# Reordering the end of the second graph layer: the token scatter queue on GpSimd, its completion counts, and the interleaving of tail work with the final block's matmuls

A Trainium2 kernel in raw Bass, reviewed for correctness before it was run.

## The reference

~~~python
import numpy as np
import jax
import jax.numpy as jnp
def _softmax(x, axis=-1):
    return jax.nn.softmax(x, axis=axis)
def _gelu(x):
    return jax.nn.gelu(x, approximate=True)
def _silu(x):
    return jax.nn.silu(x)
def _sigmoid(x):
    return jax.nn.sigmoid(x)
def _layernorm(x, axis=-1, eps=1e-05):
    m = jnp.mean(x, axis=axis, keepdims=True)
    v = jnp.var(x, axis=axis, keepdims=True)
    return (x - m) / jnp.sqrt(v + eps)
def _scatter_add(tgt, idx, src, axis=0):
    return tgt.at[idx].add(src)
def _segment_sum(src, seg, n):
    return jax.ops.segment_sum(src, seg, n)
kernel_name = 'mk_adj_ffn_d2_adj_r2_1c24be'
def setup_inputs(seed: int=0):
    np.random.seed(seed)
    _w = jnp.asarray
    def _rec_inputs():
        import jax
        import jax.numpy as jnp
        _gk = jax.random.key(seed)
        x = -0.0005207 + 1.001 * jax.random.normal(jax.random.fold_in(_gk, 1), (4096, 128), jnp.float32)
        _a = jax.random.bernoulli(jax.random.fold_in(_gk, 2), 0.000488281, (4096, 4096))
        _a = jnp.logical_or(_a, jnp.swapaxes(_a, -1, -2))
        _a = jnp.logical_or(_a, jnp.eye(4096, dtype=bool))
        _af = _a.astype(jnp.float32)
        _af = _af * jax.random.uniform(jax.random.fold_in(_gk, 3), (4096, 4096), jnp.float32, 0.05, 1)
        adj = _af
        return (x, adj)
    x, adj = _rec_inputs()
    def _L0_gnn_setup():
        import jax, jax.numpy as jnp
        import numpy as np
        THRESH = 1e-06
        EPS = 1e-08
        LN_EPS = 1e-05
        def _layer(h, M, W_in, b_in, W_out, b_out, W_self, b_self, gamma, beta):
            A = M / (jnp.sum(M, axis=0, keepdims=True) + EPS)
            mask = A > THRESH
            W = jnp.where(mask, A, 0.0)
            T = h @ W_in + b_in
            weighted_sum = jnp.einsum('ji,jd->id', W, T)
            weight_sum = jnp.sum(W, axis=0)
            has_edge = jnp.any(mask, axis=0)
            agg = jnp.where(has_edge[:, None], weighted_sum / (weight_sum[:, None] + EPS), T)
            agg = agg @ W_out + b_out
            out = agg + (h @ W_self + b_self)
            mu = jnp.mean(out, axis=-1, keepdims=True)
            var = jnp.mean(jnp.square(out - mu), axis=-1, keepdims=True)
            out = (out - mu) * jax.lax.rsqrt(var + LN_EPS) * gamma + beta
            return out
        key = jax.random.key(seed)
        ks = jax.random.split(key, 16)
        N, D_IN, D_H, D_OUT = (4096, 128, 256, 128)
        s = 0.05
        return {'node_features': jax.random.normal(ks[0], (N, D_IN), jnp.float32), 'mobility_matrix': jax.random.uniform(ks[1], (N, N), jnp.float32), 'W_in1': jax.random.normal(ks[2], (D_IN, D_H)) * s, 'b_in1': jnp.zeros((D_H,)), 'W_out1': jax.random.normal(ks[3], (D_H, D_H)) * s, 'b_out1': jnp.zeros((D_H,)), 'W_self1': jax.random.normal(ks[4], (D_IN, D_H)) * s, 'b_self1': jnp.zeros((D_H,)), 'g1': jnp.ones((D_H,)), 'be1': jnp.zeros((D_H,)), 'W_in2': jax.random.normal(ks[5], (D_H, D_OUT)) * s, 'b_in2': jnp.zeros((D_OUT,)), 'W_out2': jax.random.normal(ks[6], (D_OUT, D_OUT)) * s, 'b_out2': jnp.zeros((D_OUT,)), 'W_self2': jax.random.normal(ks[7], (D_H, D_OUT)) * s, 'b_self2': jnp.zeros((D_OUT,)), 'g2': jnp.ones((D_OUT,)), 'be2': jnp.zeros((D_OUT,))}
    _L0_gnn_all = _L0_gnn_setup()
    _L0_gnn_in = {k: v for k, v in _L0_gnn_all.items() if k in ('W_in1', 'b_in1', 'W_out1', 'b_out1', 'W_self1', 'b_self1', 'g1', 'be1', 'W_in2', 'b_in2', 'W_out2', 'b_out2', 'W_self2', 'b_self2', 'g2', 'be2')}
    del _L0_gnn_all
    def _L0_ffn_setup():
        import math
        import jax, jax.numpy as jnp
        import numpy as np
        CAPACITY_FACTOR = 1.25
        key = jax.random.key(seed)
        ks = jax.random.split(key, 5)
        B, L, D, F, E = (8, 4096, 128, 512, 8)
        h = jax.random.normal(ks[0], (B, L, D), dtype=jnp.float32)
        gate_w = jax.random.normal(ks[1], (D, E), dtype=jnp.float32) * 0.02
        gate_b = jnp.zeros((E,), dtype=jnp.float32)
        w1 = jax.random.normal(ks[2], (E, D, F), dtype=jnp.float32) * (1.0 / math.sqrt(D))
        b1 = jnp.zeros((E, F), dtype=jnp.float32)
        w2 = jax.random.normal(ks[3], (E, F, D), dtype=jnp.float32) * (1.0 / math.sqrt(F))
        b2 = jnp.zeros((E, D), dtype=jnp.float32)
        return {'h': h, 'gate_w': gate_w, 'gate_b': gate_b, 'w1': w1, 'b1': b1, 'w2': w2, 'b2': b2}
    _L0_ffn_all = _L0_ffn_setup()
    _L0_ffn_in = {k: v for k, v in _L0_ffn_all.items() if k in ('gate_w', 'gate_b', 'w1', 'b1', 'w2', 'b2')}
    del _L0_ffn_all
    def _L1_gnn_setup():
        import jax, jax.numpy as jnp
        import numpy as np
        N = 5000
        F = 128
        key = jax.random.key(seed)
        k1, k2 = jax.random.split(key)
        x = jax.random.normal(k1, (N, F), dtype=jnp.float32)
        A = jax.random.uniform(k2, (N, N), dtype=jnp.float32)
        W = jnp.ones((F,), dtype=jnp.float32)
        return {'input': x, 'A': A, 'W': W}
    _L1_gnn_all = _L1_gnn_setup()
    _L1_gnn_in = {k: v for k, v in _L1_gnn_all.items() if k in ('W',)}
    del _L1_gnn_all
    def _L1_ffn_setup():
        import jax, jax.numpy as jnp
        import numpy as np
        B, T, IN_DIM = (64, 128, 128)
        HID, OUT_DIM = (256, 128)
        N_LAYERS, N_EXPERTS, N_SHARED = (2, 16, 1)
        key = jax.random.key(seed)
        ks = jax.random.split(key, 10)
        s = 0.02
        x = jax.random.normal(ks[0], (B, T, IN_DIM), dtype=jnp.float32)
        route_id = jax.random.randint(ks[1], (B,), 0, N_EXPERTS)
        Wi = jax.random.normal(ks[2], (HID, IN_DIM), dtype=jnp.float32) * s
        bi = jnp.zeros((HID,), dtype=jnp.float32)
        Wr = jax.random.normal(ks[3], (N_LAYERS, N_EXPERTS, HID, HID), dtype=jnp.float32) * s
        br = jax.random.normal(ks[4], (N_LAYERS, N_EXPERTS, HID), dtype=jnp.float32) * s
        Ws = jax.random.normal(ks[5], (N_LAYERS, N_SHARED, HID, HID), dtype=jnp.float32) * s
        bs = jax.random.normal(ks[6], (N_LAYERS, N_SHARED, HID), dtype=jnp.float32) * s
        Wo = jax.random.normal(ks[7], (OUT_DIM, HID), dtype=jnp.float32) * s
        bo = jnp.zeros((OUT_DIM,), dtype=jnp.float32)
        return {'x': x, 'route_id': route_id, 'Wi': Wi, 'bi': bi, 'Wr': Wr, 'br': br, 'Ws': Ws, 'bs': bs, 'Wo': Wo, 'bo': bo}
    _L1_ffn_all = _L1_ffn_setup()
    _L1_ffn_in = {k: v for k, v in _L1_ffn_all.items() if k in ('route_id', 'Wi', 'bi', 'Wr', 'br', 'Ws', 'bs', 'Wo', 'bo')}
    del _L1_ffn_all
    return {'x': x, 'adj': adj, 'L0_gnn_W_in1': _L0_gnn_in['W_in1'], 'L0_gnn_b_in1': _L0_gnn_in['b_in1'], 'L0_gnn_W_out1': _L0_gnn_in['W_out1'], 'L0_gnn_b_out1': _L0_gnn_in['b_out1'], 'L0_gnn_W_self1': _L0_gnn_in['W_self1'], 'L0_gnn_b_self1': _L0_gnn_in['b_self1'], 'L0_gnn_g1': _L0_gnn_in['g1'], 'L0_gnn_be1': _L0_gnn_in['be1'], 'L0_gnn_W_in2': _L0_gnn_in['W_in2'], 'L0_gnn_b_in2': _L0_gnn_in['b_in2'], 'L0_gnn_W_out2': _L0_gnn_in['W_out2'], 'L0_gnn_b_out2': _L0_gnn_in['b_out2'], 'L0_gnn_W_self2': _L0_gnn_in['W_self2'], 'L0_gnn_b_self2': _L0_gnn_in['b_self2'], 'L0_gnn_g2': _L0_gnn_in['g2'], 'L0_gnn_be2': _L0_gnn_in['be2'], 'L0_ffn_gate_w': _L0_ffn_in['gate_w'], 'L0_ffn_gate_b': _L0_ffn_in['gate_b'], 'L0_ffn_w1': _L0_ffn_in['w1'], 'L0_ffn_b1': _L0_ffn_in['b1'], 'L0_ffn_w2': _L0_ffn_in['w2'], 'L0_ffn_b2': _L0_ffn_in['b2'], 'L1_gnn_W': _L1_gnn_in['W'], 'L1_ffn_route_id': _L1_ffn_in['route_id'], 'L1_ffn_Wi': _L1_ffn_in['Wi'], 'L1_ffn_bi': _L1_ffn_in['bi'], 'L1_ffn_Wr': _L1_ffn_in['Wr'], 'L1_ffn_br': _L1_ffn_in['br'], 'L1_ffn_Ws': _L1_ffn_in['Ws'], 'L1_ffn_bs': _L1_ffn_in['bs'], 'L1_ffn_Wo': _L1_ffn_in['Wo'], 'L1_ffn_bo': _L1_ffn_in['bo']}
def reference(x, adj, L0_gnn_W_in1, L0_gnn_b_in1, L0_gnn_W_out1, L0_gnn_b_out1, L0_gnn_W_self1, L0_gnn_b_self1, L0_gnn_g1, L0_gnn_be1, L0_gnn_W_in2, L0_gnn_b_in2, L0_gnn_W_out2, L0_gnn_b_out2, L0_gnn_W_self2, L0_gnn_b_self2, L0_gnn_g2, L0_gnn_be2, L0_ffn_gate_w, L0_ffn_gate_b, L0_ffn_w1, L0_ffn_b1, L0_ffn_w2, L0_ffn_b2, L1_gnn_W, L1_ffn_route_id, L1_ffn_Wi, L1_ffn_bi, L1_ffn_Wr, L1_ffn_br, L1_ffn_Ws, L1_ffn_bs, L1_ffn_Wo, L1_ffn_bo):
    import jax
    import jax.numpy as jnp
    def _L0_gnn_ref(node_features, mobility_matrix, W_in1, b_in1, W_out1, b_out1, W_self1, b_self1, g1, be1, W_in2, b_in2, W_out2, b_out2, W_self2, b_self2, g2, be2):
        import jax, jax.numpy as jnp
        import numpy as np
        THRESH = 1e-06
        EPS = 1e-08
        LN_EPS = 1e-05
        def _layer(h, M, W_in, b_in, W_out, b_out, W_self, b_self, gamma, beta):
            A = M / (jnp.sum(M, axis=0, keepdims=True) + EPS)
            mask = A > THRESH
            W = jnp.where(mask, A, 0.0)
            T = h @ W_in + b_in
            weighted_sum = jnp.einsum('ji,jd->id', W, T)
            weight_sum = jnp.sum(W, axis=0)
            has_edge = jnp.any(mask, axis=0)
            agg = jnp.where(has_edge[:, None], weighted_sum / (weight_sum[:, None] + EPS), T)
            agg = agg @ W_out + b_out
            out = agg + (h @ W_self + b_self)
            mu = jnp.mean(out, axis=-1, keepdims=True)
            var = jnp.mean(jnp.square(out - mu), axis=-1, keepdims=True)
            out = (out - mu) * jax.lax.rsqrt(var + LN_EPS) * gamma + beta
            return out
        h = _layer(node_features, mobility_matrix, W_in1, b_in1, W_out1, b_out1, W_self1, b_self1, g1, be1)
        h = jax.nn.relu(h)
        h = _layer(h, mobility_matrix, W_in2, b_in2, W_out2, b_out2, W_self2, b_self2, g2, be2)
        h = jax.nn.relu(h)
        return h
    def _L0_ffn_ref(h, gate_w, gate_b, w1, b1, w2, b2):
        import math
        import jax, jax.numpy as jnp
        import numpy as np
        CAPACITY_FACTOR = 1.25
        B, L, D = h.shape
        E = gate_w.shape[1]
        T = B * L
        C = max(1, math.ceil(CAPACITY_FACTOR * T / E))
        x = h.reshape(T, D)
        logits = x @ gate_w + gate_b
        probs = jax.nn.softmax(logits, axis=-1)
        idx = jnp.argmax(probs, axis=-1)
        prb = jnp.take_along_axis(probs, idx[:, None], axis=1)[:, 0]
        one_hot = jax.nn.one_hot(idx, E, dtype=jnp.float32)
        pos = (jnp.cumsum(one_hot, axis=0) * one_hot).sum(-1).astype(jnp.int32) - 1
        kept = pos < C
        pos_safe = jnp.where(kept, pos, C)
        buf = jnp.zeros((E, C, D), dtype=h.dtype).at[idx, pos_safe].set(x, mode='drop')
        hmid = jax.nn.relu(jnp.einsum('ecd,edf->ecf', buf, w1) + b1[:, None, :])
        ybuf = jnp.einsum('ecf,efd->ecd', hmid, w2) + b2[:, None, :]
        pos_g = jnp.minimum(pos, C - 1)
        y_tok = ybuf[idx, pos_g] * (prb * kept)[:, None]
        y = y_tok.reshape(B, L, D)
        y = jnp.nan_to_num(y, nan=0.0, posinf=10000.0, neginf=-10000.0)
        return y
    def _L1_gnn_ref(input, A, W):
        import jax, jax.numpy as jnp
        import numpy as np
        N = 5000
        F = 128
        hidden = input * W
        return A @ hidden
    def _L1_ffn_ref(x, route_id, Wi, bi, Wr, br, Ws, bs, Wo, bo):
        import jax, jax.numpy as jnp
        import numpy as np
        B, T, IN_DIM = (64, 128, 128)
        HID, OUT_DIM = (256, 128)
        N_LAYERS, N_EXPERTS, N_SHARED = (2, 16, 1)
        flat = x.reshape(-1, x.shape[-1])
        n_tok = flat.shape[0]
        route = jnp.repeat(route_id, n_tok // route_id.shape[0])
        h = jax.nn.relu(flat @ Wi.T + bi)
        n_layers, n_experts = (Wr.shape[0], Wr.shape[1])
        for l in range(n_layers):
            shared = (jnp.einsum('nd,shd->snh', h, Ws[l]) + bs[l][:, None, :]).mean(axis=0)
            routed = jnp.zeros_like(h)
            for e in range(n_experts):
                ye = h @ Wr[l, e].T + br[l, e]
                routed = routed + jnp.where((route == e)[:, None], ye, 0.0)
            h = jax.nn.relu(shared + routed + h)
        out = h @ Wo.T + bo
        return out.reshape(*x.shape[:-1], out.shape[-1])
    x = x + _L0_gnn_ref(_layernorm(x, axis=-1), adj, L0_gnn_W_in1, L0_gnn_b_in1, L0_gnn_W_out1, L0_gnn_b_out1, L0_gnn_W_self1, L0_gnn_b_self1, L0_gnn_g1, L0_gnn_be1, L0_gnn_W_in2, L0_gnn_b_in2, L0_gnn_W_out2, L0_gnn_b_out2, L0_gnn_W_self2, L0_gnn_b_self2, L0_gnn_g2, L0_gnn_be2)
    x = x + _L0_ffn_ref(_layernorm(x, axis=-1)[None], L0_ffn_gate_w, L0_ffn_gate_b, L0_ffn_w1, L0_ffn_b1, L0_ffn_w2, L0_ffn_b2)[0]
    x = x + _L1_gnn_ref(_layernorm(x, axis=-1), adj, L1_gnn_W)
    x = x + _L1_ffn_ref(_layernorm(x, axis=-1)[None], L1_ffn_route_id, L1_ffn_Wi, L1_ffn_bi, L1_ffn_Wr, L1_ffn_br, L1_ffn_Ws, L1_ffn_bs, L1_ffn_Wo, L1_ffn_bo)[0]
    return x
_drawn_inputs = setup_inputs
def setup_inputs(seed=0):
    import zlib
    import numpy as np
    out = dict(_drawn_inputs(seed))
    spreads = {'L0_gnn_b_in1': (0.0, 0.1),
     'L0_gnn_b_out1': (0.0, 0.1),
     'L0_gnn_b_self1': (0.0, 0.1),
     'L0_gnn_g1': (1.0, 0.2),
     'L0_gnn_be1': (0.0, 0.1),
     'L0_gnn_b_in2': (0.0, 0.1),
     'L0_gnn_b_out2': (0.0, 0.1),
     'L0_gnn_b_self2': (0.0, 0.1),
     'L0_gnn_g2': (1.0, 0.2),
     'L0_gnn_be2': (0.0, 0.1),
     'L0_ffn_gate_b': (0.0, 0.1),
     'L0_ffn_b1': (0.0, 0.8),
     'L0_ffn_b2': (0.0, 0.711),
     'L1_gnn_W': (1.0, 0.2),
     'L1_ffn_bi': (0.0, 0.8),
     'L1_ffn_bo': (0.0, 0.1)}
    factors = {'L1_ffn_Wi': 3.341,
     'L1_ffn_Wr': 7.205,
     'L1_ffn_br': 8.0,
     'L1_ffn_Ws': 7.185,
     'L1_ffn_bs': 8.0}
    for name, (base, spread) in spreads.items():
        noise = np.random.default_rng([zlib.crc32(name.encode()), seed]).standard_normal(out[name].shape)
        drawn = base * np.exp(spread * noise) if base else spread * noise
        out[name] = jnp.asarray(drawn.astype(out[name].dtype))
    for name, factor in factors.items():
        out[name] = (out[name] * factor).astype(out[name].dtype)
    return out
~~~

## The kernel before

This version passed the check below.

Parts that the change does not touch are left out, as marked.

~~~python
from contextlib import ExitStack
import concourse.bass as bass
from concourse import mybir
F32 = mybir.dt.float32
BF16 = mybir.dt.bfloat16
I8 = mybir.dt.int8
I32 = mybir.dt.int32
U32 = mybir.dt.uint32
ALU = mybir.AluOpType
ACT = mybir.ActivationFunctionType
AX = mybir.AxisListType
ds = bass.ds
P = 128
N = 4096
D = 128
DH = 256
NT = N // P
BT = 4
BW = BT * P
NB = N // BW
HT = NT // 2
HALF = HT * BW
QT = NT // 4
QUART = QT * BW
E1 = 8
F1 = 512
FK = F1 // P
CAP = -(-5 * N // (4 * E1))
CT = CAP // P
EPARTS = ((0, 3), (3, CT))
LPARTS = ((0, 2), (2, 4), (4, CT))
CHUNKS = ((0, 1), (1, 3), (3, 6), (6, 10), (10, 14), (14, 18), (18, 24), (24, 32))
FIRST = 1
XPARTS = tuple((t, t + BT) for t in range(0, NT, BT))
XC = len(XPARTS)
LAST = D - 1
WARM = 12
ROW = D + 2
E2 = 16
SEG = N // 64
SB = BW // SEG
KH = DH // P
L2 = 2
SH = SB // 2
NG = L2 * SB // SH
RAW_AT = (5, 8, 15)
# ... lines 47 to 49 left out
THRESH = 1e-6
EPS = 1e-8
LN_EPS = 1e-5
GELU_SCALE = -4096.0
SUM_MAX = 4.0 / 4096.0 / THRESH
EMPTY_SCALE = -1024.0
INF = float("inf")
BIG = 1.0e4
NOWHERE = 1.0e6
CW = 2048
NC = HALF // CW
def build(nc, A, out):
    ctx = ExitStack()
    with ctx:
        def sb(name, shape, dt=F32):
            return ctx.enter_context(nc.sbuf_tensor(name, shape, dt))
        def pb(name, shape, dt=F32):
            return ctx.enter_context(nc.psum_tensor(name, shape, dt))
        def sem(name):
            return ctx.enter_context(nc.semaphore(name))
        thr_d = nc.dram_tensor("thr_d", [NB, BW], F32).ap()
        disp_d = nc.dram_tensor("disp_d", [E1 * CAP, ROW], F32).ap()
        y_d = nc.dram_tensor("y_d", [N, D], F32).ap()
        ring = [[sb(f"ring{s}{h}", [P, HALF]) for h in range(2)] for s in range(2)]
        S = sb("S", [P, NT * D])
        U = sb("U", [P, NT * D])
        R = sb("R", [P, NT * D])
# ... lines 77 to 100 left out
        WORK = 22 * 256 + 64
# ... lines 102 to 168 left out
        WS = 4
# ... lines 170 to 173 left out
        HW = BW // 2
# ... lines 175 to 204 left out
        WEIGHTS = ((R[:, t_at:t_at + 1664 + KH], "first_weights"), (t_b1, "first_biases"), (b_us[:, D:2 * D], "b_out2_bc"),
                   (W_us[:, :, D:2 * D], "W_self2"), (gb1[:, :], "gb1"), (wgate[:, :], "gate_w"))
        zeros = U[:, 10 * ROW:10 * ROW + BW]
        FREE = -(-(10 * ROW + BW) // BW)
        NZ = N * D // (P * BW)
        FILLED = 16 * (NZ + 4)
# ... lines 211 to 213 left out
        PA = [pb(f"PA{i}", [P, BW]) for i in range(2)]
        SR = pb("SR", [P, BW])
        SM = pb("SM", [P, BW])
        T = [pb(f"T{i}", [P, BW]) for i in range(2)]
        O = [pb(f"O{i}", [P, BW]) for i in range(2)]
        HB = [PA[0], PA[1], SR, SM]
        LB = [SR, SM, O[0], O[1]]
        YB = [O[0], O[1], T[0]]
# ... lines 222 to 265 left out
        s_quart2 = sem("s_quart2")
        s_agg2 = sem("s_agg2")
        s_front2 = sem("s_front2")
        s_p2 = sem("s_p2")
        s_t2 = sem("s_t2")
        s_t2u = sem("s_t2u")
        s_mv2 = sem("s_mv2")
        s_shift = sem("s_shift")
        s_rows = sem("s_rows")
        s_rstd2 = sem("s_rstd2")
        s_xb = sem("s_xb")
        s_x1 = sem("s_x1")
# ... lines 278 to 284 left out
        s_cum = sem("s_cum")
        s_idx = sem("s_idx")
        s_sc = sem("s_sc")
        s_rin = [sem(f"s_rin{i}") for i in range(2)]
        s_tags = sem("s_tags")
# ... lines 290 to 359 left out
        def _(sp):
# ... lines 361 to 363 left out
            def load_eighth(n):
                wide = QUART // 2
                done = s_ring[slot_of(0)][n // 2] if n % 2 else s_half[n // 2]
                sp.dma_start(ring[slot_of(0)][n // 4][:, n % 4 * wide:(n % 4 + 1) * wide],
                             adjc[ds(blk(0), 1), :, n * wide:(n + 1) * wide].rearrange("o p n -> (o p) n")).then_inc(done, 16)
# ... lines 369 to 400 left out
            def block_inputs(j, slot):
                sp.wait_ge(s_clean2, j - 1)
                alone(sp)
                sp.dma_start(thr2[slot][:, :], thr_d[ds(j, 1), :].to_broadcast([P, BW])).then_inc(s_thr2[slot], 16)
            def load_xb(j):
                sp.wait_ge(s_x1, j + 1)
# ... lines 407 to 414 left out
            def refill2(j, slot):
                for n, q in enumerate(ORDER2):
                    if n < 3:
                        sp.wait_ge(s_quart2, (j - 2) * 3 + n + 1)
                    else:
                        sp.wait_ge(s_agg2, j - 1)
                    alone(sp)
                    load_quarter(sp, adjc, j, slot, q)
                    if n == 1:
                        if j == 2:
                            tail_inputs()
                        load_xb(j - 2)
                block_inputs(j, slot)
            for j in range(2, NB):
                refill2(j, 1 - j % 2)
            load_xb(NB - 2)
            for n, q in enumerate(ORDER2):
                if n < 3:
                    sp.wait_ge(s_quart2, (NB - 2) * 3 + n + 1)
                else:
                    sp.wait_ge(s_agg2, NB - 1)
                load_quarter(sp, adjT, 0, 1, q)
            load_xb(NB - 1)
            def load_weights(e, par):
                sp.dma_start(e_w1[par], A["w1"][ds(e, 1)].rearrange("o p f -> (o p) f")).then_inc(s_ein[par], 16)
                sp.dma_start(e_w2[par], A["w2"][ds(e, 1)].rearrange("o p f -> (o p) f")).then_inc(s_ein[par], 16)
                sp.dma_start(e_b1[par], A["b1"][ds(e, 1)].rearrange("o p f -> (o p) f")).then_inc(s_ein[par], 16)
                sp.dma_start(e_b2[par], A["b2_bc"][ds(e, 1)].rearrange("o p f -> (o p) f")).then_inc(s_ein[par], 16)
            sp.wait_ge(s_clean2, NB)
            alone(sp)
            load_weights(0, 0)
            sp.wait_ge(s_agg2, NB)
            sp.wait_ge(s_sc, 16 * (NT - BT))
            sp.dma_start(ring[0][0][:, :], A["Wr"][0]).then_inc(s_ring[0][0], 16)
            sp.dma_start(ring[0][1][:, 0:QUART], A["Wr"][1, :, 0:QUART]).then_inc(s_ring[0][2], 16)
            sp.wait_ge(s_sc, 16 * NT)
            def load_rows(e, par):
                sp.dma_start(tiles(e_rows[par], CT, ROW), disp_t[:, ds(e * CT, CT), :]).then_inc(s_rin[par], 16)
            load_rows(0, 0)
            load_rows(1, 1)
            load_weights(1, 1)
            sp.dma_start(ring[0][1][:, QUART:HALF], A["Wr"][1, :, QUART:HALF]).then_inc(s_ring[0][3], 16)
            for dst, name in F2_INPUTS:
                sp.dma_start(dst, A[name]).then_inc(s_wts3, 16)
            for e in range(2, E1):
                sp.wait_ge(s_xTp, e - 1)
                sp.wait_ge(s_tags, e - 1)
                alone(sp)
                load_rows(e, e % 2)
                sp.wait_ge(s_ye, e)
                alone(sp)
                load_weights(e, e % 2)
            for par in range(2):
                sp.wait_ge(s_sc2[par], 16 * CT * E1 // 2)
            for c, (lo, hi) in enumerate(CHUNKS):
                sp.dma_start(tiles(R[:, lo * D:hi * D], hi - lo), y_t[:, lo:hi, :]).then_inc(s_yin[c], 16)
            for b in range(1, NB):
                for q in range(4):
                    if q < 3:
                        sp.wait_ge(s_quart3, (b - 1) * 3 + q + 1)
                    else:
                        sp.wait_ge(s_agg3, b)
                    alone(sp)
# ... lines 478 to 485 left out
        def _(act):
# ... lines 487 to 504 left out
            def normalise(k):
                act.wait_ge(s_rstd, k + 1)
                alone(act)
                for t in range(BT):
                    zt = z1[:, t * DH:(t + 1) * DH]
                    last = nc.scalar.activation(zt, zt, ACT.Identity, bias=nm[:, t:t + 1], scale=rstd[:, t:t + 1])
                last.then_inc(s_z, 1)
            def relu_h1(k):
# ... lines 513 to 537 left out
            def tail2(i, sums):
                j, t0, t1 = TAILS2[i - 1]
                cols = slice(t0 * D, t1 * D)
                gates = slice(t0 * E1, t1 * E1)
                if i == NB:
                    act.wait_ge(s_front2, 1)
                else:
                    act.wait_ge(s_agg2, min(i, NB))
                act.wait_ge(s_t2, i)
                nc.scalar.copy(p2T[:, cols], sums).then_inc(s_p2, 1)
                act.wait_ge(s_hn2p, i)
                nc.scalar.copy(hnT[:, cols], T[1][:, cols]).then_inc(s_hn2T, 1)
                if i >= NB:
                    act.wait_ge(s_shift, i - NB + 1)
                    for t in range(t0, t1):
                        at = j * BW + t * D
                        last = nc.scalar.activation(rows[:, t * ROW:t * ROW + D], S[:, at:at + D], ACT.Identity,
                                                    bias=placed[:, BT + t:BT + t + 1], scale=rstd[:, t:t + 1])
                    last.then_inc(s_rows, 1)
                act.wait_ge(s_l2, i)
                nc.scalar.activation(ex[:, gates], lg[:, gates], ACT.Exp).then_inc(s_ex, 1)
# ... lines 559 to 562 left out
            def expert(e, par):
# ... lines 564 to 567 left out
                if e == E1 - 1:
                    for n, (lo, hi) in enumerate(LPARTS):
                        for f in range(FK):
                            q = n * FK + f
# ... lines 572 to 583 left out
            act.wait_ge(s_fin2, 1)
            for c, (lo, hi) in enumerate(CHUNKS):
                if c >= FIRST:
                    act.wait_ge(s_rstd3, c + 1)
# ... lines 588 to 646 left out
        def _(pool):
            nc.gpsimd.memset(ident[:, :], 0.0)
            nc.gpsimd.memset(onesb[:, :], 1.0)
            nc.gpsimd.memset(ones[:, :], 1.0)
            nc.gpsimd.memset(neg_half[:, 0:8], -0.5)
            pool.drain()
            nc.gpsimd.affine_select(out=ident[:, :], in_=ident[:, :], compare_op=ALU.not_equal, fill=1.0, base=0,
# ... lines 654 to 656 left out
            nc.gpsimd.memset(sel, 0.0)
            def inv_sqrt(n, var, s_in, at_in, s_out, nth, ve=ve, rstd=rstd):
                pool.wait_ge(s_in, at_in)
                alone(pool)
                nc.gpsimd.tensor_scalar(ve[:, 0:n], var, LN_EPS, 0.0, ALU.add, ALU.add).then_inc(s_ve, 1)
                pool.wait_ge(s_ve, nth)
                alone(pool)
                nc.gpsimd.tensor_tensor(rstd[:, 0:n], ve[:, 0:n], neg_half[:, 0:1].to_broadcast([P, n]), ALU.pow).then_inc(s_out, 1)
            mv8 = tiles(mv[:, :], 8, 2)
            nc.gpsimd.memset(at_last, 0.0)
            for c, (lo, hi) in enumerate(XPARTS):
                inv_sqrt(hi - lo, tiles(mv0, NT, 2)[:, lo:hi, 1], s_mv0, c + 1, s_rstd0, c + 1, ve0[:, lo:hi], rstd0[:, lo:hi])
            nc.gpsimd.memset(at_last[:, LAST:D], 1.0)
# ... lines 670 to 680 left out
            nc.gpsimd.memset(tiles(fill, 10, ROW)[:, :, D + 1], NOWHERE).then_inc(s_zero, 1)
            def moments(k):
                pool.wait_ge(s_mv, k + 1)
                alone(pool)
                nc.gpsimd.tensor_scalar(ve[:, 0:BT], mv8[:, 0:BT, 1], LN_EPS, 0.0, ALU.add, ALU.add).then_inc(s_ve, 1)
                pool.wait_ge(s_ve, XC + k + 1)
                alone(pool)
                nc.gpsimd.tensor_tensor(rstd[:, 0:BT], ve[:, 0:BT], neg_half[:, 0:1].to_broadcast([P, BT]), ALU.pow)
                pool.drain()
                nc.gpsimd.tensor_tensor(nm, nm, rstd[:, 0:BT], ALU.mult).then_inc(s_rstd, 1)
            def own_T2(k):
                pool.wait_ge(s_u2u, 2 * k + 2)
                alone(pool)
                at = cols_of(k)
                nc.gpsimd.tensor_tensor(tiles(own), tiles(U[:, at]), ne[:, blk(k) * BT:(blk(k) + 1) * BT].unsqueeze(2).to_broadcast([P, BT, D]), ALU.mult)
                pool.drain()
                nc.gpsimd.tensor_tensor(R[:, at], R[:, at], own, ALU.add).then_inc(s_own, 1)
                pool.drain()
            for k in range(NB):
                moments(k)
                own_T2(k)
            pool.wait_ge(s_u2u, 2 * NB)
            nc.gpsimd.iota(w8, pattern=[[0, BT], [-1, E1]], base=E1, channel_multiplier=0, allow_small_or_imprecise_dtypes=True)
            nc.gpsimd.iota(ends, pattern=[[0, BT], [CAP, E1]], base=CAP - 1, channel_multiplier=0, allow_small_or_imprecise_dtypes=True)
            nc.gpsimd.iota(off, pattern=[[CAP, E1]], base=-1, channel_multiplier=0, allow_small_or_imprecise_dtypes=True)
            nc.gpsimd.iota(tok, pattern=[[P, BT]], base=0, channel_multiplier=1, allow_small_or_imprecise_dtypes=True).then_inc(s_const, 1)
            pool.wait_ge(s_fill, FILLED)
            for i, (_, t0, t1) in enumerate(TAILS2, 1):
                for nth in (2 * i - 1, 2 * i):
                    pool.wait_ge(s_mv2, nth)
                    alone(pool)
                    nc.gpsimd.tensor_tensor(rstd[:, t0:t1], ve[:, t0:t1], neg_half[:, 0:1].to_broadcast([P, t1 - t0]), ALU.pow).then_inc(s_rstd2, 1)
                pool.wait_ge(s_idx, i)
                if i >= NB:
                    pool.wait_ge(s_rows, i - NB + 1)
                alone(pool)
                for t in range(t0, t1):
                    nc.gpsimd.indirect_dma_start(disp_d, bass.IndirectOffsetOnAxis(ap=idx[:, t:t + 1], axis=0),
                                                 rows[:, t * ROW:(t + 1) * ROW], None,
                                                 bounds_check=E1 * CAP - 1, oob_is_err=False).then_inc(s_sc, 16)
            for i in range(E1 // 2):
                for par in range(2):
                    for n, (lo, hi) in enumerate(parts_of(2 * i + par)):
                        pool.wait_ge(s_y, i * 4 + par * 2 + n + 1)
                        alone(pool)
                        for q in range(lo, hi):
                            nc.gpsimd.indirect_dma_start(y_d, bass.IndirectOffsetOnAxis(ap=e_idx[par][:, q:q + 1], axis=0),
                                                         e_y[par][:, q * D:(q + 1) * D], None,
                                                         bounds_check=N - 1, oob_is_err=False).then_inc(s_sc2[par], 16)
            for c, (lo, hi) in enumerate(CHUNKS):
                pool.wait_ge(s_mv3, c + 1)
                alone(pool)
                power = nc.gpsimd.tensor_tensor(rstd3[:, lo:hi], ve3[:, lo:hi], neg_half[:, 0:1].to_broadcast([P, hi - lo]), ALU.pow)
                if c < FIRST:
                    power.then_inc(s_rstd3, 1)
                else:
                    power.then_inc(s_pow3, 1)
                    pool.wait_ge(s_pow3, c - FIRST + 1)
                    alone(pool)
                    nc.gpsimd.tensor_tensor(nm3[:, lo:hi], nm3[:, lo:hi], rstd3[:, lo:hi], ALU.mult).then_inc(s_rstd3, 1)
            def step3(k, slot, rnd, prev, nxt):
                if not prev:
                    return
                powers = k + 8 + XC
                if k < NB:
                    inv_sqrt(BT, mv8[:, 0:BT, 1], s_mv4, k, s_rstd4, powers)
                    pool.wait_ge(s_hn3, k)
                else:
                    for h in range(2):
                        some = slice(h * H2, (h + 1) * H2)
                        inv_sqrt(H2, mv8[:, some, 1], s_mv4, NB + h, s_rstd4, powers + h, ve[:, some], rstd[:, some])
                    pool.wait_ge(s_hn3, NB + 1)
                alone(pool)
                nc.gpsimd.tensor_tensor(tiles(x3), tiles(x3), b_o.unsqueeze(1).to_broadcast([P, BT, D]), ALU.add).then_inc(s_x3b, 1)
                if k == NB:
                    return
# ... lines 757 to 761 left out
        def _(dve):
# ... lines 763 to 807 left out
            def verdict(k):
# ... lines 809 to 820 left out
                nc.vector.scalar_tensor_tensor(bad, smax, SUM_MAX, bad1, ALU.is_ge, ALU.add).then_inc(s_bad, 1)
                nc.vector.tensor_tensor(tiles(empties), identb.unsqueeze(1).to_broadcast([P, BT, P]), nn.unsqueeze(2).to_broadcast([P, BT, P]),
                                        ALU.mult).then_inc(s_diag, 1)
            def row_of_sums(src):
# ... lines 825 to 832 left out
                dve.drain()
                nc.vector.tensor_copy(fix_turn[0:32, :].rearrange("p (b j) -> p b j", b=16, j=32), tot.unsqueeze(2).to_broadcast([32, 16, 32]))
                dve.drain()
                nc.vector.transpose(fix_acc[0:32, :], fix_turn[0:32, :])
# ... lines 837 to 915 left out
            def layer2_inputs(k):
                dve.drain()
                for u in range(2):
# ... lines 919 to 922 left out
                    if blk(k) == FREE - 1 and u == 0:
                        dve.wait_ge(s_fill, FILLED)
                        alone(dve)
                    nc.vector.tensor_tensor(tiles(U[:, cols], 2), src[:, :, 0:D], b_us[:, 0:D].unsqueeze(1).to_broadcast([P, 2, D]), ALU.add)
                    nc.vector.tensor_tensor(tiles(R[:, cols], 2), src[:, :, D:2 * D], b_us[:, D:2 * D].unsqueeze(1).to_broadcast([P, 2, D]),
                                            ALU.add).then_inc(s_u2u, 1)
            def aggregate(k):
# ... lines 930 to 980 left out
            def lnorm_stats(src, t0, t1):
                stats(src, t1, t0)
                dve.drain()
                nc.vector.tensor_scalar(ve[:, t0:t1], mv8[:, t0:t1, 1], LN_EPS, None, ALU.add).then_inc(s_mv2, 1)
            def lnorm_scale(i, which):
                dve.wait_ge(s_rstd2, i * 2 - 1 + which)
                alone(dve)
            rows3 = tiles(rows, BT, ROW)
            def normed_rows(x1, tiles_of):
                for t in tiles_of:
                    nc.vector.tensor_scalar(rows[:, t * ROW:t * ROW + D], x1[t], mv8[:, t, 0:1], rstd[:, t:t + 1], ALU.subtract, ALU.mult)
            def add_branch(i):
                j, t0, t1 = TAILS2[i - 1]
                some = range(t0, t1)
                cols = slice(t0 * D, t1 * D)
# ... lines 996 to 1005 left out
                lnorm_stats(lambda t: ot[t], t0, t1)
                for t in some:
                    nc.vector.scalar_tensor_tensor(ot[t], ot[t], mv8[:, t, 0:1], g2, ALU.subtract, ALU.mult)
                dve.drain()
                lnorm_scale(i, 0)
                for t in some:
                    nc.vector.scalar_tensor_tensor(ot[t], ot[t], rstd[:, t:t + 1], be2, ALU.mult, ALU.add)
                dve.drain()
                dve.wait_ge(s_xb, (j + 1) * 16)
                alone(dve)
                x1 = S[:, ds(j * BW + t0 * D, (t1 - t0) * D)]
                nc.vector.scalar_tensor_tensor(x1, o2[:, cols], 0.0, xb[:, cols], ALU.max, ALU.add).then_inc(s_x1, 1)
                dve.drain()
            def route(i):
                j, t0, t1 = TAILS2[i - 1]
                n = t1 - t0
                gates = slice(t0 * E1, t1 * E1)
                l_, s_, x_, c_, o_, h_ = [v[:, gates] for v in (lg, sc, ex, cw, oh, shift)]
                w_, e_, g_ = [v[:, gates] for v in (w8, ends, gbc)]
                lmax_, esum_, slot_, tok_, over_, limit_, idx_ = [v[:, t0:t1] for v in (lmax, esum, slot_f, tok, over, limit, idx)]
                mean, scale = mv8[:, t0:t1, 0], rstd[:, t0:t1]
                def e3(ap):
                    return tiles(ap, n, E1)
                def bce(ap):
                    return ap.unsqueeze(2).to_broadcast([P, n, E1])
                def bct(ap):
                    return ap.unsqueeze(1).to_broadcast([P, n, E1])
                if i > 1:
                    dve.wait_ge(s_sc, j * (16 * BT))
                    alone(dve)
                x1 = [S[:, ds(j * BW + t * D, D)] for t in range(BT)]
                lnorm_stats(lambda t: x1[t], t0, t1)
                nc.vector.tensor_tensor(e3(h_), bct(gsum), bce(mean), ALU.mult)
                nc.vector.tensor_copy(rows3[:, t0:t1, D + 1], tok_)
                if i >= NB:
                    nc.vector.tensor_scalar(placed[:, t0:t1], mean, -1.0, None, ALU.mult)
                dve.drain()
                lnorm_scale(i, 1)
                nc.vector.tensor_tensor(e3(h_), e3(h_), bce(scale), ALU.mult)
                if i >= NB:
                    nc.vector.tensor_tensor(placed[:, BT + t0:BT + t1], placed[:, t0:t1], scale, ALU.mult).then_inc(s_shift, 1)
                else:
                    normed_rows(x1, range(t0, t1))
                dve.drain()
                nc.vector.tensor_tensor(h_, g_, h_, ALU.subtract)
                dve.wait_ge(s_lg, i)
                alone(dve)
                nc.vector.tensor_tensor(e3(l_), e3(SR[:, gates]), bce(scale), ALU.mult)
                if i < NB:
                    nc.vector.tensor_scalar(tok_, tok_, float(BW), None, ALU.add)
                dve.drain()
                nc.vector.tensor_tensor(l_, l_, h_, ALU.add)
                dve.drain()
                nc.vector.tensor_reduce(lmax_, e3(l_), AX.X, ALU.max)
                dve.drain()
                nc.vector.tensor_tensor(e3(s_), e3(l_), bce(lmax_), ALU.is_equal)
# ... lines 1062 to 1086 left out
                dve.drain()
                nc.vector.scalar_tensor_tensor(idx_, over_, NOWHERE, slot_, ALU.mult, ALU.add).then_inc(s_idx, 1)
                if i <= NB:
                    totals = SM[:, BT * E1 + t0 * E1:BT * E1 + t1 * E1]
# ... lines 1091 to 1108 left out
            for i in (NB - 1, NB, NB + 1):
                add_branch(i)
                route(i)
            dve.wait_ge(s_agg2, NB)
            nc.vector.memset(small[:, 4:8], 0.0).then_inc(s_hm, 4)
            nc.vector.memset(small[:, 8:12], 0.0).then_inc(s_out, 1)
# ... lines 1115 to 1123 left out
            def expert(e, par, rnd):
                def read(n):
# ... lines 1126 to 1128 left out
                    return nc.vector.tensor_tensor(tiles(e_y[par][:, lo * D:hi * D], hi - lo), tiles(YB[n][:, 0:(hi - lo) * D], hi - lo),
                                                   e_b2[par].unsqueeze(1).to_broadcast([P, hi - lo, D]), ALU.add)
                def scale(n):
                    for q in range(*parts_of(e)[n]):
# ... lines 1133 to 1160 left out
                elif e < E1 - 1:
# ... lines 1162 to 1167 left out
                    finite(1)
                else:
                    for n in range(len(LPARTS)):
                        read(n)
# ... lines 1172 to 1176 left out
            for e in range(E1):
                expert(e, e % 2, e // 2 if e >= 2 else None)
                if e + 2 < E1:
                    tags(e + 2, e % 2)
# ... lines 1181 to 1221 left out
            def stage_w(k, n):
                l, s = n // SB, n % SB
                if k < NB:
                    dve.wait_ge(s_wu, (k - 1) * (L2 * SB) + n + 1)
                    alone(dve)
                dst = wst[n % WS] if k < NB else last_w[n]
                e = dve.value_load(route_sb[0:1, ds((k - 1) * SB + s, 1)], min_val=0, max_val=E2 - 1)
                nc.vector.tensor_tensor(dst, ring[0][l][:, ds(e * (KH * DH), KH * DH)],
# ... lines 1230 to 1237 left out
            def relu_rows(k, g):
# ... lines 1239 to 1241 left out
                for m in range(KH):
                    src = (T, PA)[g % 2][m][:, 0:SH * SEG]
                    bias = b_last[:, l * KH + m, s:s + SH].unsqueeze(2).to_broadcast([P, SH, SEG])
                    add = nc.vector.tensor_tensor(tiles(group_rows(g, m), SH, SEG), tiles(src, SH, SEG), bias, ALU.add)
                    if m == 0:
# ... lines 1247 to 1250 left out
            def last_hn3():
                for h in range(2):
# ... lines 1253 to 1256 left out
                    dve.drain()
                    stats(lambda t: x3[:, t * D:(t + 1) * D], (h + 1) * H2, h * H2).then_inc(s_mv4, 1)
                for h in range(2):
                    dve.wait_ge(s_rstd4, NB + h)
                    alone(dve)
                    for t in range(h * H2, (h + 1) * H2):
                        c = slice(t * D, (t + 1) * D)
                        last = nc.vector.tensor_scalar(hn3[:, c], x3[:, c], mv8[:, t, 0:1], rstd[:, t:t + 1], ALU.subtract, ALU.mult)
                    last.then_inc(s_hn3, 1)
                for n in range(10, L2 * SB):
# ... lines 1267 to 1274 left out
            def inner_step3(k):
# ... lines 1276 to 1284 left out
                for t in range(BT):
                    c = slice(t * D, (t + 1) * D)
                    last = nc.vector.tensor_scalar(hn3[:, c], x3[:, c], mv8[:, t, 0:1], rstd[:, t:t + 1], ALU.subtract, ALU.mult)
                last.then_inc(s_hn3, 1)
                for n in range(2, L2 * SB):
# ... lines 1290 to 1298 left out
            def step3(k):
                if k < NB:
                    inner_step3(k)
                else:
                    last_hn3()
                dve.wait_ge(s_x3b, k)
# ... lines 1305 to 1308 left out
                if k < NB:
                    dve.wait_ge(s_fin, k)
                    alone(dve)
                    nc.vector.tensor_tensor(ob, T[0][:, :], x3, ALU.add).then_inc(s_out, 1)
                else:
                    for h in range(2):
                        at = slice(h * BW // 2, (h + 1) * BW // 2)
# ... lines 1316 to 1322 left out
        def _(pe):
# ... lines 1324 to 1347 left out
            def products(X, slot, lo, hi, s_quarter, order=range(NT), bank=None):
                out_T = PA[slot if bank is None else bank]
                for n in range(lo, hi):
                    t = order[n]
# ... lines 1352 to 1356 left out
            def products1(k, lo, hi):
                slot = slot_of(k)
                for t in range(lo, hi):
                    if k == 0:
                        for c, (first, _) in enumerate(XPARTS):
                            if t == first:
                                pe.wait_ge(s_hn, c + 1)
# ... lines 1364 to 1415 left out
            FIRST_PIECES = ((29, turn_h, 0), (30, lambda k: weight_products(), 0))
# ... lines 1417 to 1428 left out
            for k in range(1, NB):
                step(k, L1_PIECES if k > 1 else L1_PIECES[:4] + ((6, self_rows, 1),) + L1_PIECES[4:])
            def tail_a(i):
                _, t0, t1 = TAILS2[i - 1]
                pe.wait_ge(s_p2, i + 2)
                pe.wait_ge(s_t2u, i)
# ... lines 1435 to 1437 left out
            def tail_b(i):
                j, t0, t1 = TAILS2[i - 1]
                pe.wait_ge(s_x1, i + 1)
                for t in range(t0, t1):
                    at = j * BW + t * P
                    last = nc.tensor.transpose(T[1][:, t * P:(t + 1) * P], S[:, at:at + P], ident[:, :])
                last.then_inc(s_hn2p, 1)
            def tail_c(i):
                _, t0, t1 = TAILS2[i - 1]
                pe.wait_ge(s_hn2T, i)
                for t in range(t0, t1):
                    last = nc.tensor.matmul(SR[:, t * E1:(t + 1) * E1], hnT[:, t * P:(t + 1) * P], wgate[:, :], start=True, stop=True)
                last.then_inc(s_lg, 1)
            def tail_d(i):
                _, t0, t1 = TAILS2[i - 1]
                n = t1 - t0
                pe.wait_ge(s_oh, i)
                nc.tensor.matmul(SM[:, t0 * E1:t1 * E1], tri[:, :], oh[:, t0 * E1:t1 * E1], start=True, stop=False)
                for t in range(1, n):
                    nc.tensor.matmul(SM[:, (t0 + t) * E1:t1 * E1], onesb[:, :], oh[:, t0 * E1:(t1 - t) * E1], start=False, stop=t == n - 1)
                nc.tensor.matmul(SM[:, (BT + t0) * E1:(BT + t1) * E1], onesb[:, :], oh[:, t0 * E1:t1 * E1], start=True, stop=True).then_inc(s_cum, 1)
            def half_products(h, lo, hi):
                for n in range(lo, hi):
                    t = ROWS2[n]
                    at = t % HT * BW + h * HW
                    mm = nc.tensor.matmul(PA[1 - h][:, 0:HW], U[:, t * D:(t + 1) * D], ring[0][t // HT][:, at:at + HW],
                                          start=n == 0, stop=n == NT - 1)
                return mm
            def final_block():
                k = NB - 1
                half_products(0, 0, 4)
                tail_a(k)
                half_products(0, 4, 26)
                tail_b(k)
                half_products(0, 26, 31)
                tail_c(k)
                half_products(0, 31, NT).then_inc(s_front2, 1)
                half_products(1, 0, 4)
                tail_a(NB)
                half_products(1, 4, 7)
                tail_d(k)
                half_products(1, 7, 19)
                tail_b(NB)
                half_products(1, 19, 22)
                tail_c(NB)
                half_products(1, 22, 30)
                tail_d(NB)
                half_products(1, 30, NT).then_inc(s_agg2, 1)
            def step2(k, slot, rnd, prev, nxt):
                sl = 1 - slot
                if not prev:
                    pe.wait_ge(s_clean, NB - 1)
                    pe.wait_ge(s_u2u, 2 * (NB - 1))
                    done = 0
                    for n, piece, back in L1_PIECES:
                        if back == 0:
                            continue
                        if n > done:
                            products(U, sl, done, n, s_quart2, ROWS2, slot)
                        piece(NB - 1)
                        done = n
                    pe.wait_ge(s_aT, NB)
                    nc.tensor.matmul(SR[:, BT * E1:(BT + 1) * E1], ones[:, :], wgate[:, :], start=True, stop=True).then_inc(s_gsum, 1)
                    products(U, sl, done, NT - BT, s_quart2, ROWS2, slot)
                    pe.wait_ge(s_u2u, 2 * NB)
                    products(U, sl, NT - BT, NT, s_quart2, ROWS2, slot).then_inc(s_agg2, 1)
                    return
                if k == 1:
                    pe.wait_ge(s_clean, NB)
                pe.wait_ge(s_clean2, k + 1)
                pe.wait_ge(s_p2, k + 1)
                if k == NB - 1:
                    final_block()
                    return
                products(U, sl, 0, 2, s_quart2, ROWS2, slot)
# ... lines 1513 to 1517 left out
                products(U, sl, 19, 25, s_quart2, ROWS2, slot)
                tail_d(k)
                products(U, sl, 25, NT, s_quart2, ROWS2, slot).then_inc(s_agg2, 1)
            def last2(k):
                tail_a(k + 1)
# ... lines 1523 to 1525 left out
                keep_warm(1, S[:, 0:BW], PA[0])
                tail_d(k + 1)
            peeled(pe, step2, last2)
            def turn_rows(par, rnd):
                pe.wait_ge(s_rin[par], rnd * 16 + 16)
                xr = e_rows[par]
                for q in range(CT):
                    bank, c = (T[0], q) if q < BT else (T[1], 0)
                    last = nc.tensor.transpose(bank[:, c * P:(c + 1) * P], xr[:, q * ROW:q * ROW + D], ident[:, :])
                last.then_inc(s_xTp, 1)
# ... lines 1536 to 1590 left out
            def products3(k, slot, lo, hi):
                for t in range(lo, hi):
                    for c, (first, _) in enumerate(CHUNKS):
                        if t == first and k == 0:
                            if c < FIRST:
                                pe.wait_ge(s_hid, c + 1)
                            else:
                                pe.wait_ge(s_hid2, c + 1 - FIRST)
                    if t % QT == 0:
# ... lines 1600 to 1605 left out
            def turn_sum_half(h):
                pe.wait_ge(s_oT, NB + 2 + h)
                pe.wait_ge(s_out, NB)
                for t in range(h * H2, (h + 1) * H2):
                    last = nc.tensor.transpose(T[h][:, t * P:(t + 1) * P], oT[:, t * P:(t + 1) * P], ident[:, :])
                last.then_inc(s_oTt, 1)
            def turn_hn3_half(h):
                pe.wait_ge(s_hn3, NB + h)
                for t in range(h * H2, (h + 1) * H2):
                    last = nc.tensor.transpose(T[h][:, t * P:(t + 1) * P], hn3[:, t * P:(t + 1) * P], ident[:, :])
                last.then_inc(s_hn3p, 1)
# ... lines 1617 to 1637 left out
            def routed(k, g):
# ... lines 1639 to 1644 left out
                if l == 1:
                    pe.wait_ge(s_l, (k - 1) * NG + g - SB // SH + 1)
                    if k == NB:
                        pe.wait_ge(s_lv, g - SB // SH + 1)
                weights = wst if k < NB else last_w
                for pair in range(SH // 2):
                    s0 = half * SH + 2 * pair
# ... lines 1652 to 1666 left out
            def out_proj(k):
                if k < NB:
                    pe.wait_ge(s_l, k * NG)
                for t in range(BT):
# ... lines 1671 to 1673 left out
                    for kk in range(KH):
                        mm = nc.tensor.matmul(T[t // 2 if k == NB else 0][:, t * D:(t + 1) * D], h_a[:, kk * BW + t * P:kk * BW + (t + 1) * P],
                                              w_o[:, kk * D:(kk + 1) * D], start=kk == 0, stop=kk == KH - 1)
                    if t == BT - 1 or k == NB and t == 1:
# ... lines 1678 to 1705 left out
def kernel(**inputs):
# ... lines 1707 to 1719 left out
    L = {
# ... lines 1721 to 1735 left out
        "gate_b_bc": _np.tile(bc(g["L0_ffn_gate_b"]), (1, BT)),
# ... lines 1737 to 1753 left out
    for name, a in L.items():
        a = _np.ascontiguousarray(a)
        arrays[f"in_{name}"] = a
        A[name] = nc.dram_tensor(f"in_{name}", a.shape, _mybir.dt.from_np(a.dtype), kind="ExternalInput").ap()
    out = nc.dram_tensor("out_x", (N, D), F32, kind="ExternalOutput").ap()
# ... lines 1759 to 1762 left out
~~~

## The change

The change shortens the serial stretch at the end of the second graph layer. GpSimd no longer issues all four row scatters of the second-to-last block before it computes the next inverse square roots; it spreads them around those short power instructions, so the vector engine gets its statistics back sooner. The vector engine's waits on the scatter count are refitted to the new issue order, and an intermediate scatter wait on the sync queue is dropped. On the tensor engine the pieces of the last tails move to earlier points among the half-block products.

~~~diff
--- before.py
+++ after.py
@@ -443,9 +443,8 @@
             sp.wait_ge(s_clean2, NB)
             alone(sp)
             load_weights(0, 0)
             sp.wait_ge(s_agg2, NB)
-            sp.wait_ge(s_sc, 16 * (NT - BT))
             sp.dma_start(ring[0][0][:, :], A["Wr"][0]).then_inc(s_ring[0][0], 16)
             sp.dma_start(ring[0][1][:, 0:QUART], A["Wr"][1, :, 0:QUART]).then_inc(s_ring[0][2], 16)
             sp.wait_ge(s_sc, 16 * NT)
             def load_rows(e, par):
@@ -704,21 +703,39 @@
             nc.gpsimd.iota(ends, pattern=[[0, BT], [CAP, E1]], base=CAP - 1, channel_multiplier=0, allow_small_or_imprecise_dtypes=True)
             nc.gpsimd.iota(off, pattern=[[CAP, E1]], base=-1, channel_multiplier=0, allow_small_or_imprecise_dtypes=True)
             nc.gpsimd.iota(tok, pattern=[[P, BT]], base=0, channel_multiplier=1, allow_small_or_imprecise_dtypes=True).then_inc(s_const, 1)
             pool.wait_ge(s_fill, FILLED)
-            for i, (_, t0, t1) in enumerate(TAILS2, 1):
-                for nth in (2 * i - 1, 2 * i):
-                    pool.wait_ge(s_mv2, nth)
-                    alone(pool)
-                    nc.gpsimd.tensor_tensor(rstd[:, t0:t1], ve[:, t0:t1], neg_half[:, 0:1].to_broadcast([P, t1 - t0]), ALU.pow).then_inc(s_rstd2, 1)
-                pool.wait_ge(s_idx, i)
-                if i >= NB:
-                    pool.wait_ge(s_rows, i - NB + 1)
+            def power(i, which):
+                _, t0, t1 = TAILS2[i - 1]
+                pool.wait_ge(s_mv2, 2 * i - 1 + which)
                 alone(pool)
+                nc.gpsimd.tensor_tensor(rstd[:, t0:t1], ve[:, t0:t1], neg_half[:, 0:1].to_broadcast([P, t1 - t0]), ALU.pow).then_inc(s_rstd2, 1)
+            def send(t0, t1):
                 for t in range(t0, t1):
                     nc.gpsimd.indirect_dma_start(disp_d, bass.IndirectOffsetOnAxis(ap=idx[:, t:t + 1], axis=0),
                                                  rows[:, t * ROW:(t + 1) * ROW], None,
                                                  bounds_check=E1 * CAP - 1, oob_is_err=False).then_inc(s_sc, 16)
+            for k in range(1, NB):
+                power(k, 0)
+                power(k, 1)
+                pool.wait_ge(s_idx, k)
+                alone(pool)
+                if k < NB - 1:
+                    send(0, BT)
+            send(0, 2)
+            power(NB, 0)
+            send(2, 3)
+            power(NB, 1)
+            send(3, BT)
+            for h in range(2):
+                i = NB + h
+                if h == 1:
+                    power(i, 0)
+                    power(i, 1)
+                pool.wait_ge(s_idx, i)
+                pool.wait_ge(s_rows, h + 1)
+                alone(pool)
+                send(h * H2, (h + 1) * H2)
             for i in range(E1 // 2):
                 for par in range(2):
                     for n, (lo, hi) in enumerate(parts_of(2 * i + par)):
                         pool.wait_ge(s_y, i * 4 + par * 2 + n + 1)
@@ -1029,10 +1046,11 @@
                 def bce(ap):
                     return ap.unsqueeze(2).to_broadcast([P, n, E1])
                 def bct(ap):
                     return ap.unsqueeze(1).to_broadcast([P, n, E1])
+                sent = j * BT if i < NB else j * BT - 1 if i == NB else j * BT + H2
                 if i > 1:
-                    dve.wait_ge(s_sc, j * (16 * BT))
+                    dve.wait_ge(s_sc, 16 * sent)
                     alone(dve)
                 x1 = [S[:, ds(j * BW + t * D, D)] for t in range(BT)]
                 lnorm_stats(lambda t: x1[t], t0, t1)
                 nc.vector.tensor_tensor(e3(h_), bct(gsum), bce(mean), ALU.mult)
@@ -1466,24 +1484,24 @@
             def final_block():
                 k = NB - 1
                 half_products(0, 0, 4)
                 tail_a(k)
-                half_products(0, 4, 26)
+                half_products(0, 4, 20)
                 tail_b(k)
-                half_products(0, 26, 31)
+                half_products(0, 20, 26)
                 tail_c(k)
-                half_products(0, 31, NT).then_inc(s_front2, 1)
-                half_products(1, 0, 4)
+                half_products(0, 26, NT).then_inc(s_front2, 1)
+                half_products(1, 0, 1)
+                tail_d(k)
+                half_products(1, 1, 3)
                 tail_a(NB)
-                half_products(1, 4, 7)
-                tail_d(k)
-                half_products(1, 7, 19)
+                half_products(1, 3, 16)
                 tail_b(NB)
-                half_products(1, 19, 22)
+                half_products(1, 16, 20)
                 tail_c(NB)
-                half_products(1, 22, 30)
+                half_products(1, 20, 26)
                 tail_d(NB)
-                half_products(1, 30, NT).then_inc(s_agg2, 1)
+                half_products(1, 26, NT).then_inc(s_agg2, 1)
             def step2(k, slot, rnd, prev, nxt):
                 sl = 1 - slot
                 if not prev:
                     pe.wait_ge(s_clean, NB - 1)
~~~

## The check

The check is the build for the chip, then a run in the instruction-level simulator with its race detector on. The run must end, and the outputs must be finite and agree with the reference within bounds. The ways it can end:

A. it passes
B. a data race: two accesses to the same memory (SBUF, PSUM or DRAM) that nothing orders, a PSUM bank conflict among them
C. a semaphore race: a wait that different increments can meet, or an increment or clear that is not ordered with a wait and can change what the wait sees
D. deadlock or hang: instructions wait on each other for ever, whether the build finds the cycle, the simulator stops, or the run times out
E. NaN or inf turns up in an output or on the way
F. wrong values: finite, but they differ from the reference by more than the check allows
G. a read of memory that was never written or still holds another tile's data, or an access out of bounds
H. the build refuses the kernel: no space, an operand or instruction that the hardware rules do not allow, or a check of the builder such as low-precision accumulation
I. the chip stops the program with an error

## The review, before the run

Constants: NB = 8, BT = 4, NT = 32, and H2 is taken as 2. From its uses, `TAILS2` has nine entries. Tails 1 to 7 cover four tiles each. Tails 8 and 9 cover tiles 0-1 and 2-3 of block 7.

**Scatter semaphore `s_sc` (highest risk).** Several DMAs in flight share it. The Trainium skill's DMA page says a partial count does not show which transfers landed, so each wait is checked here against everything that can have been issued by then.
- Tails 2 to 7 wait for `16 * j * BT`, as before. The next group is issued only after `s_idx`, which follows that wait.
- Tail 8 waits for 7·4 − 1 = 27 transfers. GpSimd has issued 24, then `send(0, 2)`, then `send(2, 3)`, which is 27. The 28th, `send(3, BT)`, sits behind `power(NB, 1)`, which needs `s_mv2` ≥ 16. The vector engine raises that in `route(8)` after the wait. The count is exact.
- Tail 9 waits for 30: 28 plus the two of `h = 0`. The last two sit behind `s_idx` ≥ 9, set later in `route(9)`. Exact.
- SP still waits for the full `16 * NT` before `load_rows`. Its old wait for 28 would now be ambiguous, because transfers 28 to 30 can overlap; that wait is gone.

**Reuse of `rows` and `idx`.**
- In `route(8)` the vector engine writes `rows3[:, t0:t1, D + 1]` and `idx` for tiles 0-1. ScalarE writes those rows after `s_shift`. Both follow the 27 wait, so the block-6 sends of tiles 0, 1 and 2 have landed.
- The send of tile 3 may still be in flight, but it reads only tile 3's row and index column.
- Tiles 2-3 are rewritten only in `route(9)`, or by ScalarE after `s_shift` ≥ 2. Both follow the 30 wait.
- Scatters into `disp_d` could already overlap each other within a group and between tails 8 and 9.

**Deadlock.**
- `power(8, 0)` needs `s_mv2` ≥ 15 from `add_branch(8)`, whose visible lines take no scatter wait. `send(2, 3)` follows it, so the 27 wait can be met.
- `route(9)` needs the `h = 0` sends. These need `s_idx` 8 and `s_rows` 1, which depend only on `route(8)` and ScalarE's tail 8.
- `power(9, 0)` follows those sends and is needed by `add_branch(9)`, which precedes the 30 wait. No cycle.
- `s_rstd2` still gets 18 increments, in the order of its waits.

**Removed SP wait before the `Wr` loads.** `ring[0]` is last read by `half_products`, and `s_agg2` ≥ NB covers that. The last increment of `s_agg2` follows `tail_d(8)`, which waits for `s_oh` 8, itself later than the 27 wait. `rows` cannot lie under `ring[0]`, since it is in use while the products read that ring. The old wait did not cover the sends of tails 8 and 9 either.

**Tensor engine order.**
- The ranges 0-4-20-26-32 and 0-1-3-16-20-26-32 each cover 32 products once, so `start` and `stop` still fall at the ends.
- `tail_d(7)` now precedes `tail_a(8)`. It needs `s_oh` 7 from `route(7)`, and the vector engine runs that before `add_branch(8)`, so it cannot depend on `tail_a(8)`.
- `PA[0]` is first written after `tail_a(7)`, whose `s_p2` wait covers ScalarE's copy.
- The `T[1]`, `hnT`, `SR`, `SM` and `oh` handoffs keep their order: a, b, c, d of tail 7 all precede b of tail 8.

**`rstd` and `ve`.** `power(9, ·)` writes columns 2-3; ScalarE's tail 8 reads columns 0-1. Within one tail each vector write of `ve` follows a wait on the previous power.

**Python scope.** `def power` and the later `power = nc.gpsimd.tensor_tensor(...)` share a name in one function, but every call precedes the rebinding. `H2` is already used in this block and in the vector block.

**Numerics and shapes.** No operand or order of accumulation changes.

The place that deserves the least trust is the pair of counts 27 and 30. Both come out exact. What remains is the hidden code, such as an `s_sc` wait that is not shown.

A 91%, B 3%, C 2%, D 2%, E 0.3%, F 0.7%, G 0.3%, H 0.5%, I 0.2%.

Forecast: A

## The result

The version passed the check. It also gave the right result on a Trainium2 chip.

## An earlier try

An earlier version of this change failed with a semaphore race:

~~~text
SemaphoreRace: SP (I-275) waits for semaphore $181 s_sc >= 448, which can be met by Pool (I-4221) (incremented it to 448) and also by Pool (I-4230) (incremented it to 480): on hardware the wait may pass after either.
~~~

From that version to this one:

~~~diff
--- before.py
+++ after.py
@@ -438,19 +438,18 @@
             def load_weights(e, par):
                 sp.dma_start(e_w1[par], A["w1"][ds(e, 1)].rearrange("o p f -> (o p) f")).then_inc(s_ein[par], 16)
                 sp.dma_start(e_w2[par], A["w2"][ds(e, 1)].rearrange("o p f -> (o p) f")).then_inc(s_ein[par], 16)
                 sp.dma_start(e_b1[par], A["b1"][ds(e, 1)].rearrange("o p f -> (o p) f")).then_inc(s_ein[par], 16)
                 sp.dma_start(e_b2[par], A["b2_bc"][ds(e, 1)].rearrange("o p f -> (o p) f")).then_inc(s_ein[par], 16)
             sp.wait_ge(s_clean2, NB)
             alone(sp)
             load_weights(0, 0)
             sp.wait_ge(s_agg2, NB)
-            sp.wait_ge(s_sc, 16 * (NT - BT))
             sp.dma_start(ring[0][0][:, :], A["Wr"][0]).then_inc(s_ring[0][0], 16)
             sp.dma_start(ring[0][1][:, 0:QUART], A["Wr"][1, :, 0:QUART]).then_inc(s_ring[0][2], 16)
             sp.wait_ge(s_sc, 16 * NT)
             def load_rows(e, par):
                 sp.dma_start(tiles(e_rows[par], CT, ROW), disp_t[:, ds(e * CT, CT), :]).then_inc(s_rin[par], 16)
             load_rows(0, 0)
             load_rows(1, 1)
             load_weights(1, 1)
             sp.dma_start(ring[0][1][:, QUART:HALF], A["Wr"][1, :, QUART:HALF]).then_inc(s_ring[0][3], 16)
~~~

## Which parts matter

Each of these was run through the same check:

- the change without its part at lines 721 to 721 (from `for i in range(E1 // 2):`) of the kernel before: deadlocked ("DeadlockException: Deadlock detected! / simulate(): machine quiescent with 43 timeline(s) still parked — deadlock: /   core 0 I-11583: parked on DeviceAcquire { device: Engine { engine: PE, component: WAIT_STAGE }, role: OTHER, parts: DeviceParts { mask: 65535, mode: 0 } }")
- the change without its part at lines 1470 to 1485 (from `half_products(0, 4, 26)`) of the kernel before: passed the check

## Why

The whole earlier try differs from this version by one line. That pair shows what the new scatter order does to one count on `s_sc`, the one SP waited for; the other counts are read from the code.

**The SP wait.** The earlier try kept `sp.wait_ge(s_sc, 16 * (NT - BT))`, which is 448 or 28 transfers. The tool reported that the count could be met by the increment to 448 and also by the one to 480.

Before the change the same wait was unambiguous, by reading the code. The vector engine's `route(8)` itself waited for 448. SP's preceding `sp.wait_ge(s_agg2, NB)` follows `tail_d(NB)`, which waits for `s_oh` 8 from `route(8)`. So 448 had been reached before SP looked.

Now `route(8)` waits for only 27 transfers. The 28th may still be in flight when transfers 29 and 30 start, so 448 no longer names a definite set. Removing the wait removes the race. SP's remaining `sp.wait_ge(s_sc, 16 * NT)` is the full total, and nothing later can meet it.

**The wait in `route(8)`.** Here `j` is 7, so `sent` is 27.
- GpSimd sends 4 × 6 = 24 in its loop, two by `send(0, 2)` and one by `send(2, 3)`.
- The 28th stands behind `power(NB, 1)`, which needs `s_mv2` ≥ 16.
- That increment is the second of tail 8, made by `lnorm_stats` after the scatter wait.

So exactly 27 can have been issued. The 28th reads tile 3's row and index, while tail 8 writes only tiles 0 and 1.

Keeping 448 here would hang (not run). In the vector engine's code the scatter wait stands before `lnorm_stats`. In GpSimd's code `power(NB, 1)` stands before `send(3, BT)`. The vector engine would wait for the 28th transfer, and GpSimd for the statistics behind that wait.

**The wait in `route(9)`.** It asks for 28 + `H2` = 30 transfers, which is the 480 in the tool text. The last two wait for `s_idx` 9, set later in the same `route`. Left at 448, this wait would have the defect of the SP wait: nothing visible orders the landing of transfer 28 before it (not run).

**The `Wr` loads.** They overwrite part of `ring[0]`, last read by `half_products`. `half_products(1, 26, NT).then_inc(s_agg2, 1)` and SP's `s_agg2` wait order the two. Dropping the scatter wait does not loosen this.

**GpSimd order.** With the inserted block before `for i in range(E1 // 2):` left out, the run deadlocked. By reading, `power` and `send` are then defined but never called. In vector code order `lnorm_scale(1, 0)` comes first and waits for `s_rstd2`; the increments visible for it are in `power`. That run shows the block is needed. It does not test its counts.

**Tensor engine order.** With the old order of `final_block` and the rest of the change kept, the check passed. The new ranges again cover 32 products per half once, so `start` and `stop` keep their places. The scatter change therefore does not need the rearrangement to pass; the rearrangement without the scatter change was not run.

**Not settled.** No run shows `sent` altered alone. What the old SP wait guarded is not shown, since the memory layout is left out. No timing is shown, so whether the serial stretch became shorter is open.

## On a chip

This version also gave the right result on a Trainium2 chip, but one correct run does not show that every possible order of DMA completions is safe. The Trainium skill's page "DMA: Bandwidth & Descriptors" says that transfers sharing a semaphore can fill each other's count, so the case for safety here rests on the counts read from the code (27, 30 and 32, and the unchanged ones of tails 2 to 7) and on the race detector.

## The review in hindsight

The forecast was right. The deciding step was to ask, for each `s_sc` wait, what the greatest number of transfers issued by then could be: "The 28th, `send(3, BT)`, sits behind `power(NB, 1)`, which needs `s_mv2` ≥ 16." The same question on the SP queue gave "Its old wait for 28 would now be ambiguous, because transfers 28 to 30 can overlap". That is the semaphore race the earlier try reported, with 448 and 480.

One link is missing. The review does not say why the same SP wait was sound before. The old `route(8)` waited for 448, and `s_agg2` ≥ `NB` lies behind `tail_d(NB)`, so the count had already been reached. With that link the deletion is seen as a consequence of lowering `route(8)`'s wait from 28 to 27 transfers.

Taking `H2` as 2 was an inference from its uses. The value 480 in the earlier try, 30 transfers, agrees with it.

## What to carry to other kernels

When the issue order of transfers that share one semaphore changes, recount every wait on it on every queue, including queues whose own code was not reordered. Each wait whose count no earlier wait has already forced should equal the number that can have been issued by then, with the next transfer held behind something that follows the wait, unless the next transfer is itself issued only behind a wait that forces that count. A wait can be sound only because another engine's wait already forced the count; lowering that other wait can make it ambiguous, as the earlier try showed.
